# Macaron block: block-quantized gated FFN, causal attention, second gated FFN

A Trainium2 kernel in raw Bass, and a series of changes to it. Each change is traced through the code, then its result is given.

The kernel runs three phases over `x_sb`, which holds the whole input in SBUF: a half-weighted gated FFN, causal attention, and a second FFN, in the order `PHASES = (0, ATTENTION, NP)`. In the FFN phases VectorE computes layer-norm statistics, Pool finishes the reciprocal root and the block scales, ScalarE applies activations and evacuates PSUM, and TensorE transposes and multiplies fp16 high and low parts. Activations are quantized in blocks of `BL = 16`, with per-block scales split into two fp16 halves such as `hsh` and `hsl`. Most working buffers are carved from one `arena` tensor, whose offsets are reused between phases. All ordering is by hand: most steps increment a counting semaphore of their own once per trip, and readers wait for the trip's count, directly or through a later step's semaphore.

## The inputs

The reference program's inputs, by name, type and shape:

~~~text
L0_attn_x: float32 [4, 2048, 256]
L0_attn_Wq: float32 [256, 256]
L0_attn_Wk: float32 [256, 256]
L0_attn_Wv: float32 [256, 256]
L0_ffn_w_gate: float32 [704, 256]
L0_ffn_w_up: float32 [704, 256]
L0_ffn_w_down: float32 [256, 704]
~~~

## The kernel

This version passes the check below. Parts that the changes do not touch are left out, as marked.

~~~python
import concourse.bass as bass
from concourse import mybir
from contextlib import ExitStack
def macaron_block_kernel(nc, x_in, wq_in, wk_in, wv_in, wg_in, wu_in, wd_in, out):
    f32, f16, bf16, i32 = mybir.dt.float32, mybir.dt.float16, mybir.dt.bfloat16, mybir.dt.int32
    ALU, ACT, AX = mybir.AluOpType, mybir.ActivationFunctionType, mybir.AxisListType
    RMAX = bass.bass_isa.ReduceOp.max
    P = 128
    B, T, D = x_in.shape
    F = wg_in.shape[0]
    NT = B * T // P
    TB = T // P
    NP = NT // 2
    BL = 16
    XB, HB = D // BL, F // BL
    KT = D // P
    FT, FR = F // P, F % P
    WR = 8
    WP = F // WR
    GT = 4
    NG = TB // GT
    GW = GT * P
    HF = F // 2
    LN_EPS = 1e-5
    SCALE_MIN = 1e-12
    SIXTH = 1.0 / 6.0
    NUDGE = 1.0 + 3.0 * 2.0 ** -23
    MAGIC = 2.0 ** 22
    MAGIC_MIN = 1.25 * MAGIC
    SPLIT9 = 2.0 ** 15 + 1.0
    EXP_BITS = 0x7F800000
    INV_BITS = 0x7F000000
    X_UP, H_UP, W_UP = 2.0 ** 10, 2.0 ** 12, 2.0 ** 13
    H_INV_BITS = INV_BITS + (12 << 23) - 2 ** 31
    Y_UP = 2.0 ** 6
    P_LN = 15.0 * 0.6931471805599453
    NEG = -3.0e38
    W_MIN, M_MIN = 2.0 ** -100, 2.0 ** -60
    ATTENTION = -1
    PHASES = (0, ATTENTION, NP)
    GU_ORDER = [(m, kt, pl) for m in range(2) for kt in range(KT) for pl in range(2)]
    WD_HI, WD_LO, WD_MIX, WD_HI_SHIFTED = 0, FT, 2 * FT, 2 * FT + 2
    WD_COLS = [(0, P * m) for m in range(FT)] + [(1, P * m) for m in range(FT)] + [(0, P * FT), (1, P * FT)] + [
        (0, FR + P * m) for m in range(FT)]
    DN_EV = -(-len(WD_COLS) // 4)
    DOWN_STEPS = [(m, w + m) for m in range(FT) for w in (WD_HI, WD_LO)] + [(FT, WD_MIX), (FT, WD_MIX + 1)] + [
        (FT + 1 + m, WD_HI_SHIFTED + m) for m in range(FT)]
    ctx = ExitStack()
    with ctx:
        def sb(name, shape, dt):
            return ctx.enter_context(nc.sbuf_tensor(name, shape, dt))
        def sem(name):
            return ctx.enter_context(nc.semaphore(name))
        x_sb = sb("x_sb", [P, NT * D], f32)
        wguT = sb("wguT", [P, KT, 2, 2 * F], f16)
        wdT = sb("wdT", [P, 3 * FT + 2, D], f16)
        m_sb = sb("m_sb", [P, KT, 2, D], f16)
        wv_sb = sb("wv_sb", [P, KT, 2, D], f16)
        id16 = sb("id16", [P, P], f16)
        id32 = sb("id32", [P, P], f32)
        mask = sb("mask", [P, P], f32)
        cst = sb("cst", [P, 8], f32)
        half_neg = sb("half_neg", [P, GT], f32)
        eps_col = sb("eps_col", [P, GT], f32)
        split9 = sb("split9", [P, HB], f32)
        x_up = sb("x_up", [P, GT], f32)
        C_G, C_U, C_D, C_V, C_M = range(5)
        ARENA = 29 * 1024
        arena = sb("arena", [P, ARENA], f32)
        at = [0]
        def carve(cols, dt=f32):
            words = cols if dt in (f32, i32) else (cols + 1) // 2
            words += -words % 8
            v = arena[:, at[0]:at[0] + words]
            at[0] += words
            assert at[0] <= ARENA, at[0]
            return (v if dt == f32 else v.bitcast(dt))[:, 0:cols]
        xst = carve(2 * 6)
        xmv = carve(4)
        xve = carve(2)
        xr = carve(2)
        xz = carve(2 * D)
        xam = carve(2 * XB)
        xsn = carve(2 * XB)
        xri = carve(2 * XB)
        xsp = carve(2 * XB)
        xsa = carve(2 * XB)
        xsd = carve(2 * XB)
        xsh = carve(2 * XB, f16)
        xsl = carve(2 * XB, f16)
        xy = carve(2 * D)
        xe = carve(2 * D, bf16)
        xt = carve(2 * D)
        xg = carve(2 * D, f16)
        xq = carve(2 * 2 * D, f16)
        xT = [carve(2 * 2 * KT * P, f16) for _ in range(2)]
        x_end = at[0]
        sg = [carve(F) for _ in range(2)]
        h = [carve(F) for _ in range(2)]
# ... lines 100 to 104 left out
        hT = [carve(2 * F, f16) for _ in range(2)]
        ham = [carve(HB) for _ in range(2)]
        hsn = [carve(HB) for _ in range(2)]
        hri = [carve(HB) for _ in range(2)]
        hs = [carve(HB) for _ in range(2)]
        hsp = [carve(HB) for _ in range(2)]
        hsa = [carve(HB) for _ in range(2)]
        hsd = [carve(HB) for _ in range(2)]
        hsh = [carve(HB, f16) for _ in range(2)]
        hsl = [carve(HB, f16) for _ in range(2)]
        hmx = [carve(1) for _ in range(2)]
        hpw = [carve(1) for _ in range(4)]
        hin = [carve(1) for _ in range(2)]
        hfc = [carve(1) for _ in range(2)]
        at[0] = x_end
# ... lines 120 to 124 left out
        FW = F + FR
        phl = [carve(2 * WR * D, f16) for _ in range(2)] + [carve(2 * 2 * FW, f16)]
        NBW = [WR * XB, WR * XB, 2 * HB]
# ... lines 128 to 140 left out
        NS = TB // GT + 1
        zst = carve(GT * 6)
        zmv = carve(GT * 2)
        zve = carve(GT)
        zrs = carve(GT)
        zru = carve(GT)
        zf = carve(GT * D)
        zq = [carve(GT * D, f16) for _ in range(2)]
# ... lines 149 to 156 left out
        ps = ctx.enter_context(nc.psum_tensor("ps", [P, 8, 512], f32))
# ... lines 158 to 165 left out
        ld_w = [sem(f"loaded_{n}") for n in ("gate", "up", "down", "q", "k", "v")]
        ld_x = [sem(f"loaded_x{b}") for b in range(B)]
        consts_made = sem("consts_made")
        id_zeroed = sem("id_zeroed")
# ... lines 170 to 177 left out
        v_hi, w_floor, m_floor = sem("wv_hi"), sem("w_floor"), sem("m_floor")
        x_bn, x_stat, x_ve, x_rstd, x_z, x_amax, x_sn, x_rin, x_y, x_e, x_t, x_g, x_sp, x_sa, x_sd, x_sh, x_sl, x_q = (
            sem("x_" + n) for n in ("bn", "stats", "var_eps", "rstd", "z", "amax", "nudged", "rin", "y", "e", "t", "g",
                                    "sp", "sa", "sd", "shi", "slo", "q"))
        x_tr, x_T = sem("x_transposed"), sem("x_T_ready")
        g_mm, u_mm = sem("gate_product"), sem("up_product")
        h_silu, h_h, h_amax, h_sn, h_rin, h_mx, h_pw, h_in = (
            sem("h_" + n) for n in ("silu", "h", "amax", "nudged", "rin", "max", "pow", "inv"))
        h_y, h_e, h_t, h_g, h_s, h_sp, h_sa, h_sd, h_sh, h_sl, h_q = (
            sem("h_" + n) for n in ("y", "e", "t", "g", "s", "sp", "sa", "sd", "shi", "slo", "q"))
        h_tr, h_T, d_mm, h_fc, res = sem("h_transposed"), sem("h_T_ready"), sem("down_product"), sem("res_factor"), sem("res_added")
        z_bn, z_stat, z_ve, z_rs, z_ru, z_z, z_hi, z_lo = (
            sem("z_" + n) for n in ("bn", "stats", "var_eps", "rstd", "rstd_up", "z", "hi", "lo"))
        aux_mm, aux_hi, aux_lo = sem("aux_product"), sem("aux_hi"), sem("aux_lo")
# ... lines 192 to 197 left out
        def blocks(v, tiles, n):
            return v.rearrange("p (t j b) -> p t b j", t=tiles, j=BL)
        def w_views(m):
            if m < 2:
                src = raw[m][0:WP, :].rearrange("p (r b j) -> p r b j", r=WR, j=BL)
                hl = phl[m][0:WP, :].rearrange("p (l r j b) -> p l r b j", l=2, r=WR, j=BL)
            else:
                src = raw[2].rearrange("p (t b j) -> p t b j", t=2, j=BL)
                hl = phl[2].rearrange("p (l t f) -> p l t f", l=2, t=2)[:, :, :, 0:F].rearrange(
                    "p l t (j b) -> p l t b j", j=BL)
            return src, hl[:, 0], hl[:, 1]
        def col(v, c, rows=P):
            return v[0:rows, c:c + 1]
        def has_next(i, last):
            return not (last and i // GT == NG - 1)
        def fills(last):
            order = []
            for i in range(TB + 1):
                if i < TB and i % GT == 0 and has_next(i, last):
                    order += [("z", i, k) for k in range(KT)]
                if i:
                    order += [("p", i - 1, c) for c in range((i - 1) // GT + 1)]
            return order
        NFILL = len(fills(False))
        NCHUNK = sum(i // GT + 1 for i in range(TB))
        def chunks_before(i):
            return sum(k // GT + 1 for k in range(i))
        def key_slot(c, i):
            return NS - 1 if c == 0 and i < GT else c
        def next_slot(i):
            nxt = i // GT + 1
            return (NS - 1, 0) if nxt == NG else (nxt, nxt % 2)
        x_dram = x_in.rearrange("b (t p) d -> b p t d", p=P)
        o_dram = out.rearrange("b (t p) d -> b p t d", p=P)
        block = ctx.enter_context(nc.Block())
        @block.sync
        def _(sp):
            sp.dma_start(raw[0][0:WP, :], wg_in.rearrange("(p r) k -> p (r k)", r=WR)).then_inc(ld_w[0], 16)
            sp.dma_start(raw[1][0:WP, :], wu_in.rearrange("(p r) k -> p (r k)", r=WR)).then_inc(ld_w[1], 16)
            sp.dma_start(raw[2].rearrange("p (t k) -> p t k", t=2),
                         wd_in.rearrange("(t p) k -> p t k", p=P)).then_inc(ld_w[2], 16)
            for n, (dst, src) in enumerate(((wq_raw, wq_in), (wk_raw, wk_in), (wv_raw, wv_in))):
                sp.dma_start(dst.rearrange("p (t k) -> p t k", t=KT),
                             src.rearrange("(t p) k -> p t k", p=P)).then_inc(ld_w[3 + n], 16)
            for b in range(B):
                sp.dma_start(x_sb[:, b * TB * D:(b + 1) * TB * D].rearrange("p (t d) -> p t d", d=D),
                             x_dram[b]).then_inc(ld_x[b], 16)
            if ATTENTION in PHASES:
                for b in range(B):
                    sp.wait_ge(aux_lo, (4 * b + 1) * GT)
                    if b:
                        sp.wait_ge(pv_chunk, b * NCHUNK)
                    for k in range(KT):
                        sp.dma_start(zT[:, k, :, 0:GW], zT[:, k, :, (NS - 1) * GW:NS * GW]).then_inc(keys_copied, 16)
                    sp.dma_start(vs[:, 0:GT, :, :], vs[:, (NS - 1) * GT:NS * GT, :, :]).then_inc(keys_copied, 16)
            for b in range(B):
                sp.wait_ge(res, NT + (b + 1) * TB)
                sp.dma_start(o_dram[b], x_sb[:, b * TB * D:(b + 1) * TB * D].rearrange("p (t d) -> p t d", d=D)
                             ).then_inc(stored, 16)
            sp.wait_ge(stored, 16 * B)
        def pool_x_rstd(q):
            nc.gpsimd.wait_ge(x_stat, q + 1)
            nc.gpsimd.tensor_tensor(xve, xmv.rearrange("p (t c) -> p t c", c=2)[:, :, 1], eps_col[:, 0:2],
                                    ALU.add).then_inc(x_ve, 1)
            nc.gpsimd.wait_ge(x_ve, q + 1)
            nc.gpsimd.tensor_tensor(xr, xve, half_neg[:, 0:2], ALU.pow).then_inc(x_rstd, 1)
        def pool_x_scale(q):
            g = nc.gpsimd
            g.wait_ge(x_rin, q + 1)
            g.tensor_tensor(blocks(xy, 2, XB), blocks(xz, 2, XB),
                            xri.rearrange("p (t b) -> p t b", t=2).unsqueeze(3).to_broadcast([P, 2, XB, BL]),
                            ALU.mult).then_inc(x_y, 1)
            g.tensor_scalar(xsp, xam, -X_UP * SIXTH, -X_UP * SCALE_MIN, ALU.mult, ALU.min).then_inc(x_sp, 1)
            g.wait_ge(x_sp, q + 1)
            g.tensor_tensor(xsa, xsp, split9[:, 0:2 * XB], ALU.mult).then_inc(x_sa, 1)
            g.wait_ge(x_sa, q + 1)
            g.tensor_tensor(xsd, xsa, xsp, ALU.subtract).then_inc(x_sd, 1)
            g.wait_ge(x_sd, q + 1)
            g.tensor_tensor(xsh, xsa, xsd, ALU.subtract).then_inc(x_sh, 1)
            g.wait_ge(x_sh, q + 1)
            g.tensor_tensor(xsl, xsp, xsh, ALU.subtract).then_inc(x_sl, 1)
        def pool_h(n, u):
            g = nc.gpsimd
            g.wait_ge(h_rin, n + 1)
            g.tensor_tensor(blocks(hy[u], 1, HB), blocks(h[u], 1, HB),
                            hri[u].unsqueeze(1).unsqueeze(3).to_broadcast([P, 1, HB, BL]), ALU.mult).then_inc(h_y, 1)
            g.tensor_scalar(hs[u], ham[u], SIXTH, SCALE_MIN, ALU.mult, ALU.max).then_inc(h_s, 1)
            g.wait_ge(h_s, n + 1)
            g.wait_ge(h_in, n + 1)
            g.tensor_tensor(hsp[u], hs[u], hin[u].to_broadcast([P, HB]), ALU.mult).then_inc(h_sp, 1)
            g.wait_ge(h_sp, n + 1)
            g.tensor_tensor(hsa[u], hsp[u], split9[:, 0:HB], ALU.mult).then_inc(h_sa, 1)
            g.wait_ge(h_sa, n + 1)
            g.tensor_tensor(hsd[u], hsa[u], hsp[u], ALU.subtract).then_inc(h_sd, 1)
            g.wait_ge(h_sd, n + 1)
            g.tensor_tensor(hsh[u], hsa[u], hsd[u], ALU.subtract).then_inc(h_sh, 1)
            g.wait_ge(h_sh, n + 1)
            g.tensor_tensor(hsl[u], hsp[u], hsh[u], ALU.subtract).then_inc(h_sl, 1)
        def pool_z_rstd(g):
            nc.gpsimd.wait_ge(z_stat, g + 1)
            nc.gpsimd.tensor_tensor(zve, zmv.rearrange("p (t c) -> p t c", c=2)[:, :, 1], eps_col[:],
                                    ALU.add).then_inc(z_ve, 1)
            nc.gpsimd.wait_ge(z_ve, g + 1)
            nc.gpsimd.tensor_tensor(zrs, zve, half_neg[:, 0:GT], ALU.pow).then_inc(z_rs, 1)
            nc.gpsimd.wait_ge(z_rs, g + 1)
            nc.gpsimd.tensor_tensor(zru, zrs, x_up[:], ALU.mult).then_inc(z_ru, 1)
        def pool_pair(gp, x23=True, x1=True):
            pool_h(2 * gp, 0)
            if x23:
                pool_x_scale(gp + 2)
            pool_h(2 * gp + 1, 1)
            if x1:
                pool_x_rstd(gp + 3)
        @block.gpsimd
        def _(pool):
            g = nc.gpsimd
            g.memset(am, 0.0)
            g.memset(half_neg[:], -0.5)
            g.memset(eps_col[:], LN_EPS)
            g.memset(split9[:], SPLIT9)
            g.memset(x_up[:], X_UP)
            g.memset(id16[:], 0.0)
            g.memset(id32[:], 0.0)
            g.memset(mask[:], 0.0).then_inc(id_zeroed, 1)
            pool.wait_ge(id_zeroed, 1)
            for v in (id16[:], id32[:]):
                g.affine_select(out=v, in_=v, compare_op=ALU.not_equal, fill=1.0, base=0, pattern=[[-1, P]],
                                channel_multiplier=1)
            g.affine_select(out=mask[:], in_=mask[:], compare_op=ALU.is_ge, fill=NEG, base=0, pattern=[[-1, P]],
                            channel_multiplier=1).then_inc(consts_made, 1)
            pool.wait_ge(w_col, 4)
            g.partition_all_reduce(gam, am, P, RMAX).then_inc(w_gmax, 1)
            pool.wait_ge(m_amax, 1)
            g.partition_all_reduce(mgm, mam, P, RMAX).then_inc(m_gmax, 1)
            for first in PHASES:
                if first == ATTENTION:
                    pool_z_rstd(0)
                    pool_z_rstd(1)
                    with pool.Fori(0, B * NG - 2) as i:
                        pool_z_rstd(i + 2)
                    continue
                for q in range(2):
                    pool_x_rstd(first + q)
                    pool_x_scale(first + q)
                pool_x_rstd(first + 2)
                with pool.Fori(0, NP - 3) as i:
                    pool_pair(i + first)
                pool_pair(first + NP - 3, x1=False)
                pool_pair(first + NP - 2, x23=False, x1=False)
                pool_pair(first + NP - 1, x23=False, x1=False)
        def act_x_e(q):
            nc.scalar.wait_ge(x_y, q + 1)
            if not isinstance(q, int) or q >= 1:
                nc.scalar.wait_ge(x_g, q)
            nc.scalar.activation(xe, xy, ACT.Abs, scale=MAGIC).then_inc(x_e, 1)
        def act_x_T(q, par):
            nc.scalar.wait_ge(x_tr, q + 1)
            if not isinstance(q, int) or q >= 2:
                nc.scalar.wait_ge(g_mm, 2 * q - 2)
                nc.scalar.wait_ge(u_mm, 2 * q - 2)
            nc.scalar.activation(xT[par], ps_xT, ACT.Copy).then_inc(x_T, 1)
        def act_silu(n, u, first):
            nc.scalar.wait_ge(g_mm, n + 1)
            if not first:
                nc.scalar.wait_ge(h_h, n - 1)
            nc.scalar.activation(sg[u].rearrange("p (a c) -> p a c", a=2), ps_gate, ACT.Silu,
                                 scale=cst[:, C_G:C_G + 1]).then_inc(h_silu, 1)
        def act_h_T(n, u):
            nc.scalar.wait_ge(h_tr, n + 1)
            nc.scalar.activation(hT[u], ps_hT[:, 0:2 * F], ACT.Copy).then_inc(h_T, 1)
        def act_h_e(n, u):
            nc.scalar.wait_ge(h_y, n + 1)
            nc.scalar.activation(he[u], hy[u], ACT.Abs, scale=MAGIC).then_inc(h_e, 1)
# ... lines 371 to 382 left out
        def act_z_hi(g):
            nc.scalar.wait_ge(z_z, g + 1)
            nc.scalar.activation(zq[0], zf, ACT.Copy).then_inc(z_hi, 1)
        def aux_dst(u, slot, par):
            if u < KT:
                return [yT[par][:, u, pl, :] for pl in range(2)]
            t = slot * GT + 2 * (u - KT)
            return [vs[:, t:t + 2, pl, :] for pl in range(2)]
        def aux_src(u):
            return ps_a if u < KT else ps_a.rearrange("p (t d) -> p t d", d=D)
        def act_aux_hi(a, u, slot, par):
            nc.scalar.wait_ge(aux_mm, a + 1)
            nc.scalar.activation(aux_dst(u, slot, par)[0], aux_src(u), ACT.Copy, scale=Y_UP / (X_UP * W_UP)
                                 ).then_inc(aux_hi, 1)
        def act_prob(q, i):
            k, w = i % 2, (i + 1) * P
            nc.scalar.wait_ge(s_bias, q + 1)
            nc.scalar.activation(prob[:, 0:w], ps_s[:, 0:w], ACT.Exp, bias=sbias, scale=cst[:, C_M:C_M + 1],
                                 accum_out=rsum[k]).then_inc(p_exp, 1)
            nc.scalar.wait_ge(p_exp, q + 1)
            nc.scalar.activation(pq[k][0][:, 0:w], prob[:, 0:w], ACT.Copy).then_inc(p_hi, 1)
        def act_batch(b, last):
            for i in range(TB):
                g = b * NG + i // GT
                act_prob(b * TB + i, i)
                if has_next(i, last):
                    act_aux_hi((g + 1) * GT + i % GT, i % GT, *next_slot(i))
                if i % GT == 1 and not (last and i // GT >= NG - 2):
                    act_z_hi(g + 2)
        def act_attention(act):
            act_z_hi(0)
            for u in range(GT):
                act_aux_hi(u, u, NS - 1, 0)
            act_z_hi(1)
            with act.Fori(0, B - 1) as b:
                act_batch(b, False)
            act_batch(B - 1, True)
# ... lines 420 to 435 left out
                for v in range(2):
                    i = nc.scalar.activation(dstv[:, v], srcv[:, v], ACT.Copy)
                i.then_inc(w_ev, 1)
            for e in range(DN_EV):
                act.wait_ge(w_tr, len(GU_ORDER) + e + 1)
                k = min(4, len(WD_COLS) - 4 * e)
                nc.scalar.activation(wdT[:, 4 * e:4 * e + k, :].rearrange("p k n -> p (k n)"),
                                     ps[:, e % 2, :].bitcast(f16)[:, 0:k * D], ACT.Copy).then_inc(w_ev, 1)
            for first in PHASES:
                if first == ATTENTION:
                    act_attention(act)
                    continue
                for q in range(2):
                    act_x_e(first + q)
                    if q == 0:
                        act_x_T(first, 0)
                act_pair(first, 1, first=True)
                with act.Fori(0, (NP - 4) // 2) as i:
                    act_pair(i * 2 + (first + 1), 0)
                    act_pair(i * 2 + (first + 2), 1)
                act_pair(first + NP - 3, 0)
                act_pair(first + NP - 2, 1, x23=False)
                act_pair(first + NP - 1, 0, x23=False, xt_next=False)
                n = 2 * (first + NP)
                act_h_T(n - 2, 0)
                act_h_e(n - 1, 1)
                act_h_T(n - 1, 1)
        V = nc.vector
        def dve_x_stats(q, xcol):
            for t in range(2):
                i = V.bn_stats(xst[:, 6 * t:6 * t + 6], x_sb[:, bass.ds(xcol + t * D, D)])
            i.then_inc(x_bn, 1)
        def dve_x_aggr(q):
            V.wait_ge(ld_x[B - 1], 16)
            V.wait_ge(x_bn, q + 1)
            if not isinstance(q, int) or q >= 1:
                V.wait_ge(x_ve, q)
            for t in range(2):
                i = V.bn_aggr(xmv[:, 2 * t:2 * t + 2], xst[:, 6 * t:6 * t + 6])
            i.then_inc(x_stat, 1)
        def dve_x_z(q, xcol):
            V.wait_ge(x_rstd, q + 1)
            if not isinstance(q, int) or q >= 1:
                V.wait_ge(x_y, q)
            for t in range(2):
                i = V.tensor_scalar(blocks(xz[:, t * D:(t + 1) * D], 1, XB)[:, 0],
                                    x_sb[:, bass.ds(xcol + t * D, D)].rearrange("p (b j) -> p b j", j=BL),
                                    col(xmv, 2 * t), col(xr, t), ALU.subtract, ALU.mult)
            i.then_inc(x_z, 1)
        def dve_x_amax(q):
            V.wait_ge(x_z, q + 1)
            if not isinstance(q, int) or q >= 1:
                V.wait_ge(x_sp, q)
            V.tensor_reduce(xam.rearrange("p (t b) -> p t b", t=2), blocks(xz, 2, XB), axis=AX.X, op=ALU.max,
                            apply_absolute_value=True).then_inc(x_amax, 1)
        def dve_x_nudged(q):
            V.wait_ge(x_amax, q + 1)
            V.tensor_scalar(xsn, xam, SIXTH * NUDGE, SCALE_MIN * NUDGE, ALU.mult, ALU.max).then_inc(x_sn, 1)
        def dve_x_rin(q):
            V.wait_ge(x_sn, q + 1)
            V.reciprocal(xri, xsn).then_inc(x_rin, 1)
        def dve_x_t(q):
            V.wait_ge(x_e, q + 1)
            V.scalar_tensor_tensor(xt, xe, MAGIC_MIN, xy, ALU.max, ALU.add).then_inc(x_t, 1)
        def dve_x_g(q):
            V.wait_ge(x_t, q + 1)
            V.scalar_tensor_tensor(xg, xe, MAGIC_MIN, xt, ALU.max, ALU.subtract).then_inc(x_g, 1)
        def dve_x_q(q, pl):
            if pl == 0:
                V.wait_ge(x_g, q + 1)
                V.wait_ge(x_sl, q + 1)
                if not isinstance(q, int) or q >= 1:
                    V.wait_ge(x_tr, q)
            s = (xsh, xsl)[pl].rearrange("p (t b) -> p t b", t=2)
            for t in range(2):
                i = V.tensor_tensor(xq[:, (2 * t + pl) * D:(2 * t + pl + 1) * D].rearrange("p (j b) -> p j b", j=BL),
                                    xg[:, t * D:(t + 1) * D].rearrange("p (j b) -> p j b", j=BL),
                                    s[:, t, :].unsqueeze(1).to_broadcast([P, BL, XB]), ALU.mult)
            if pl == 1:
                i.then_inc(x_q, 1)
        def dve_h(n, u, first):
            V.wait_ge(u_mm, n + 1)
            V.wait_ge(h_silu, n + 1)
            if not first:
                V.wait_ge(h_y, n - 1)
            V.scalar_tensor_tensor(h[u].rearrange("p (a c) -> p a c", a=2), ps_up, cst[:, C_U:C_U + 1],
                                   sg[u].rearrange("p (a c) -> p a c", a=2), ALU.mult, ALU.mult).then_inc(h_h, 1)
        def dve_h_amax(n, u):
            V.wait_ge(h_h, n + 1)
            V.tensor_reduce(ham[u].unsqueeze(1), blocks(h[u], 1, HB), axis=AX.X, op=ALU.max,
                            apply_absolute_value=True).then_inc(h_amax, 1)
        def dve_h_nudged(n, u):
            V.wait_ge(h_amax, n + 1)
            V.tensor_scalar(hsn[u], ham[u], SIXTH * NUDGE, SCALE_MIN * NUDGE, ALU.mult, ALU.max).then_inc(h_sn, 1)
        def dve_h_rin(n, u):
            V.wait_ge(h_sn, n + 1)
            V.reciprocal(hri[u], hsn[u]).then_inc(h_rin, 1)
        def dve_h_max(n, u):
            V.tensor_reduce(hmx[u], hsn[u], axis=AX.X, op=ALU.max).then_inc(h_mx, 1)
        def dve_h_pow(n, u, w):
            V.wait_ge(h_mx, n + 1)
            V.tensor_scalar(hpw[w].bitcast(i32), hmx[u].bitcast(i32), EXP_BITS, None, ALU.bitwise_and
                            ).then_inc(h_pw, 1)
        def dve_h_inv(n, u, w):
            V.wait_ge(h_pw, n + 1)
            V.tensor_scalar(hin[u].bitcast(i32), hpw[w].bitcast(i32), -1, H_INV_BITS, ALU.mult, ALU.add
                            ).then_inc(h_in, 1)
        def dve_h_t(n, u):
            V.wait_ge(h_e, n + 1)
            V.scalar_tensor_tensor(ht[u], he[u], MAGIC_MIN, hy[u], ALU.max, ALU.add).then_inc(h_t, 1)
        def dve_h_g(n, u):
            V.wait_ge(h_t, n + 1)
            V.scalar_tensor_tensor(hg[u], he[u], MAGIC_MIN, ht[u], ALU.max, ALU.subtract).then_inc(h_g, 1)
        def dve_h_q(n, u, pl, first):
            if pl == 0:
                V.wait_ge(h_g, n + 1)
                V.wait_ge(h_sl, n + 1)
                if not first:
                    V.wait_ge(h_tr, n - 1)
            i = V.tensor_tensor(hq[u][:, pl * F:(pl + 1) * F].rearrange("p (j b) -> p j b", j=BL),
                                hg[u].rearrange("p (j b) -> p j b", j=BL),
                                (hsh, hsl)[pl][u].unsqueeze(1).to_broadcast([P, BL, HB]), ALU.mult)
            if pl == 1:
                i.then_inc(h_q, 1)
        def dve_res_factor(n, u, w):
            V.tensor_scalar(hfc[u], hpw[w], cst[:, C_D:C_D + 1], None, ALU.mult).then_inc(h_fc, 1)
        def dve_res(n, xcol, u):
            V.wait_ge(d_mm, n + 1)
            V.wait_ge(h_fc, n + 1)
            xs = x_sb[:, bass.ds(xcol, D)]
            V.scalar_tensor_tensor(xs, ps_dn, hfc[u], xs, ALU.mult, ALU.add).then_inc(res, 1)
        def dve_pair(gp, p, first=False, x23=True, x1=True):
            for u in range(2):
                n, v = 2 * gp + u, 1 - u
                prev = not (first and u == 0)
                dve_h(n, u, first)
                if prev:
                    dve_h_t(n - 1, v)
                dve_h_amax(n, u)
# ... lines 575 to 583 left out
                w = n_slot(gp, u)
                dve_h_pow(n, u, w)
                if u == 0 and x23:
                    dve_x_z(gp + 2, (p + 2) * (2 * D))
                if u == 1 and x23:
                    dve_x_t(gp + 2)
                dve_h_inv(n, u, w)
                if u == 0 and x23:
                    dve_x_amax(gp + 2)
                if u == 1 and x1:
                    dve_x_stats(gp + 3, (p + 3) * (2 * D))
                if not first:
                    dve_res_factor(n - 2, u, n_slot(gp, u, back=1))
                if u == 0 and x23:
                    dve_x_nudged(gp + 2)
                if u == 1 and x23:
                    dve_x_g(gp + 2)
                if not first:
                    dve_res(n - 2, (p * 2 + (u - 2)) * D, u)
                if u == 0 and x23:
                    dve_x_rin(gp + 2)
                if u == 1 and x23:
                    dve_x_q(gp + 2, 0)
                    dve_x_q(gp + 2, 1)
                if u == 1 and x1:
                    dve_x_aggr(gp + 3)
        slot_parity = [0]
        def n_slot(gp, u, back=0):
            return (2 * (slot_parity[0] + back) + u) % 4
        def dve_z_stats(g, col):
            for t in range(GT):
                i = V.bn_stats(zst[:, 6 * t:6 * t + 6], x_sb[:, bass.ds(col + t * D, D)])
            i.then_inc(z_bn, 1)
            V.wait_ge(ld_x[B - 1], 16)
            V.wait_ge(z_bn, g + 1)
            if not isinstance(g, int) or g >= 1:
                V.wait_ge(z_ve, g)
            for t in range(GT):
                i = V.bn_aggr(zmv[:, 2 * t:2 * t + 2], zst[:, 6 * t:6 * t + 6])
            i.then_inc(z_stat, 1)
        def dve_z(g, col):
            V.wait_ge(z_ru, g + 1)
            if not isinstance(g, int) or g >= 1:
                V.wait_ge(z_hi, g)
                V.wait_ge(z_lo, g)
            for t in range(GT):
                i = V.tensor_scalar(zf[:, t * D:(t + 1) * D], x_sb[:, bass.ds(col + t * D, D)], zmv[:, 2 * t:2 * t + 1],
                                    zru[:, t:t + 1], ALU.subtract, ALU.mult)
            i.then_inc(z_z, 1)
        def dve_z_lo(g):
            V.wait_ge(z_hi, g + 1)
            V.tensor_tensor(zq[1], zf, zq[0], ALU.subtract).then_inc(z_lo, 1)
        def dve_z_T(k, fill, bank, slot):
            V.wait_ge(t_full, fill + 1)
            V.tensor_copy(zT[:, k, :, slot * GW:(slot + 1) * GW], ps_t[bank].rearrange("p (l c) -> p l c", l=2)
                          ).then_inc(t_read, 1)
        def dve_aux_lo(a, u, slot, par):
            V.wait_ge(aux_hi, a + 1)
            hi, lo = aux_dst(u, slot, par)
            V.scalar_tensor_tensor(lo, aux_src(u), Y_UP / (X_UP * W_UP), hi, ALU.mult, ALU.subtract
                                   ).then_inc(aux_lo, 1)
        def dve_softmax(q, i):
            w = (i + 1) * P
            V.wait_ge(s_mm, q + 1)
            V.tensor_tensor(ps_s[:, w - P:w], ps_s[:, w - P:w], mask[:], ALU.add).then_inc(s_mask, 1)
            V.wait_ge(s_mask, q + 1)
            V.tensor_reduce(smax, ps_s[:, 0:w], axis=AX.X, op=ALU.max, negate=True).then_inc(s_max, 1)
            V.wait_ge(s_max, q + 1)
            V.tensor_scalar(sbias, smax, cst[:, C_M:C_M + 1], P_LN, ALU.mult, ALU.add).then_inc(s_bias, 1)
        def dve_p_lo(q, i):
            k, w = i % 2, (i + 1) * P
            V.wait_ge(p_hi, q + 1)
            V.tensor_tensor(pq[k][1][:, 0:w], prob[:, 0:w], pq[k][0][:, 0:w], ALU.subtract).then_inc(p_lo, 1)
        def dve_p_T(fill, par, bank, chunk, idx):
            V.wait_ge(t_full, fill + 1)
            if idx >= 2:
                V.wait_ge(pv_chunk, chunk - 1)
            V.tensor_copy(pT[par], ps_t[bank]).then_inc(t_read, 1)
        def dve_attention_add(q, i, chunks, col):
            V.reciprocal(rrec, rsum[i % 2]).then_inc(o_rec, 1)
            V.wait_ge(o_rec, q + 1)
            V.tensor_scalar(ofac, rrec, cst[:, C_V:C_V + 1], None, ALU.mult).then_inc(o_fac, 1)
            V.wait_ge(o_fac, q + 1)
            V.wait_ge(pv_chunk, chunks)
            xs = x_sb[:, bass.ds(col, D)]
            V.scalar_tensor_tensor(xs, ps_o, ofac, xs, ALU.mult, ALU.add).then_inc(o_add, 1)
        def dve_batch(b, last):
            order = fills(last)
# ... lines 672 to 710 left out
        def _(dve):
# ... lines 712 to 723 left out
            dve.wait_ge(w_gmax, 1)
            V.tensor_scalar(gam, gam, W_MIN, None, ALU.max).then_inc(w_floor, 1)
            dve.wait_ge(w_floor, 1)
            V.tensor_scalar(gpw.bitcast(i32), gam.bitcast(i32), EXP_BITS, None, ALU.bitwise_and).then_inc(w_pow, 1)
            dve.wait_ge(w_pow, 1)
            V.tensor_scalar(gin.bitcast(i32), gpw.bitcast(i32), -1, INV_BITS, ALU.mult, ALU.add).then_inc(w_inv, 1)
            for c, f in ((C_G, 1.0 / (X_UP * W_UP)), (C_U, 1.0 / (X_UP * W_UP)), (C_D, 0.5 / (H_UP * W_UP)),
                         (C_V, 1.0 / Y_UP)):
                V.tensor_scalar(cst[:, c:c + 1], gpw[:, c:c + 1], f, None, ALU.mult)
            dve.wait_ge(w_inv, 1)
            V.tensor_scalar(gup, gin, W_UP, None, ALU.mult)
            V.tensor_scalar(gnu, gin, -W_UP, None, ALU.mult).then_inc(w_cst, 1)
            dve.wait_ge(w_cst, 1)
            wv_hi, wv_lo = (wv_sb[:, :, l, :] for l in range(2))
            wvr = wv_raw.rearrange("p (t k) -> p t k", t=KT)
            V.tensor_scalar(wv_hi, wvr, gup[:, 3:4], None, ALU.mult).then_inc(v_hi, 1)
            for m in range(3):
                rows = WP if m < 2 else P
# ... lines 742 to 745 left out
                dve.wait_ge(w_small, 3 * m + 2)
                V.tensor_scalar(bsp[m][r], bs[m][r], gnu[r, m:m + 1], None, ALU.mult).then_inc(w_small, 1)
                V.reciprocal(bri[m][r], bsn[m][r]).then_inc(w_rin, 1)
                dve.wait_ge(w_rin, m + 1)
                row = raw[m][r].rearrange("p (b j) -> p b j", j=BL)
                V.tensor_tensor(row, row, bri[m][r].unsqueeze(2).to_broadcast([rows, nb, BL]), ALU.mult
                                ).then_inc(w_y, 1)
                if m == 0:
# ... lines 754 to 756 left out
                e, g = pe_[r, 0:nb * BL], pg[r, 0:nb * BL]
                V.scalar_tensor_tensor(raw[m][r], e, MAGIC_MIN, raw[m][r], ALU.max, ALU.add).then_inc(w_t, 1)
                dve.wait_ge(w_t, m + 1)
                V.scalar_tensor_tensor(g, e, MAGIC_MIN, raw[m][r], ALU.max, ALU.subtract).then_inc(w_ng, 1)
                dve.wait_ge(w_ng, m + 1)
                dve.wait_ge(w_small, 3 * m + 3)
                V.tensor_tensor(row, g.rearrange("p (b j) -> p b j", j=BL),
                                bsp[m][r].unsqueeze(2).to_broadcast([rows, nb, BL]), ALU.mult).then_inc(w_q32, 1)
                dve.wait_ge(w_hi, m + 1)
                src, hi, lo = w_views(m)
# ... lines 767 to 775 left out
            dve.wait_ge(m_gmax, 1)
            V.tensor_scalar(mgm, mgm, M_MIN, None, ALU.max).then_inc(m_floor, 1)
            dve.wait_ge(m_floor, 1)
            V.tensor_scalar(mpw.bitcast(i32), mgm.bitcast(i32), EXP_BITS, None, ALU.bitwise_and).then_inc(m_pow, 1)
            dve.wait_ge(m_pow, 1)
            V.tensor_scalar(min_.bitcast(i32), mpw.bitcast(i32), -1, INV_BITS, ALU.mult, ALU.add).then_inc(m_inv, 1)
            V.tensor_scalar(cst[:, C_M:C_M + 1], mpw, 1.0 / (X_UP * Y_UP) / D ** 0.5, None, ALU.mult)
            dve.wait_ge(m_inv, 1)
            V.tensor_scalar(mup, min_, W_UP, None, ALU.mult).then_inc(m_up, 1)
            dve.wait_ge(m_up, 1)
            m_ps = ps[:, 4, :].rearrange("p (t k) -> p t k", t=KT)
            V.tensor_scalar(m_sb[:, :, 0, :], m_ps, mup, None, ALU.mult).then_inc(m_hi, 1)
            dve.wait_ge(m_hi, 1)
            V.scalar_tensor_tensor(m_sb[:, :, 1, :], m_ps, mup, m_sb[:, :, 0, :], ALU.mult, ALU.subtract
                                   ).then_inc(m_lo, 1)
            for first in PHASES:
# ... lines 792 to 794 left out
                if first == 0:
                    for b in range(B):
                        dve.wait_ge(ld_x[b], 16)
                else:
                    dve.wait_ge(o_add, NT)
# ... lines 800 to 833 left out
        def pe_x_T(q):
            nc.tensor.wait_ge(x_q, q + 1)
            if not isinstance(q, int) or q >= 1:
                nc.tensor.wait_ge(x_T, q)
            for c in range(2 * 2 * KT):
                i = nc.tensor.transpose(ps_xT[:, c * P:(c + 1) * P], xq[:, c * P:(c + 1) * P], id16[:])
            i.then_inc(x_tr, 1)
        def pe_h_T(n, u):
            nc.tensor.wait_ge(h_q, n + 1)
            if not isinstance(n, int) or n >= 1:
                nc.tensor.wait_ge(h_T, n)
            for c in range(2 * F // P):
                i = nc.tensor.transpose(ps_hT[:, c * P:(c + 1) * P], hq[u][:, c * P:(c + 1) * P], id16[:])
            i.then_inc(h_tr, 1)
        def pe_down(n, u):
            nc.tensor.wait_ge(h_T, n + 1)
            if not isinstance(n, int) or n >= 1:
                nc.tensor.wait_ge(res, n)
            for s, (c, w) in enumerate(DOWN_STEPS):
                i = nc.tensor.matmul(ps_dn, hT[u][:, c * P:(c + 1) * P], wdT[:, w, :], start=(s == 0),
                                     stop=(s == len(DOWN_STEPS) - 1))
            i.then_inc(d_mm, 1)
# ... lines 856 to 872 left out
        def gate_up(par, u, which):
            pst = (ps_gate, ps_up)[which]
            xv = xT[par].rearrange("p (t l k c) -> p t l k c", t=2, l=2, k=KT)
            for a in range(2):
                lo = which * F + a * HF
                steps = [(kt, xl, wl) for kt in range(KT) for xl, wl in ((0, 0), (0, 1), (1, 0))]
                for s, (kt, xl, wl) in enumerate(steps):
                    i = nc.tensor.matmul(pst[:, a, :], xv[:, u, xl, kt, :], wguT[:, kt, wl, lo:lo + HF],
                                         start=(s == 0), stop=(s == len(steps) - 1))
            return i
# ... lines 883 to 893 left out
        PASSES = ((0, 0), (0, 1), (1, 0))
# ... lines 895 to 909 left out
        def pe_scores(q, i):
            y = yT[i // GT % 2]
            qc = i % GT * P
            for c in range(i // GT + 1):
                w = min((i + 1) * P - c * GW, GW)
                k0 = key_slot(c, i) * GW
                for s, (k, (yl, zl)) in enumerate((k, p) for k in range(KT) for p in PASSES):
                    m = nc.tensor.matmul(ps_s[:, c * GW:c * GW + w], y[:, k, yl, qc:qc + P], zT[:, k, zl, k0:k0 + w],
                                         start=(s == 0), stop=(s == KT * 3 - 1))
            m.then_inc(s_mm, 1)
        def pe_prob_T(i, c, bank):
            n = min(GT, i + 1 - c * GT)
            for pl in range(2):
                for k in range(n):
                    t = nc.tensor.transpose(ps_t[bank][:, pl * GW + k * P:pl * GW + (k + 1) * P],
                                            pq[i % 2][pl][:, (c * GT + k) * P:(c * GT + k + 1) * P], id16[:])
            return t
        def pe_pv(i, c, par):
            n = min(GT, i + 1 - c * GT)
            for k in range(n):
                vt = key_slot(c, i) * GT + k
                for s, (pl, vl) in enumerate(PASSES):
                    m = nc.tensor.matmul(ps_o, pT[par][:, pl * GW + k * P:pl * GW + (k + 1) * P], vs[:, vt, vl, :],
                                         start=(c == 0 and k == 0 and s == 0),
                                         stop=(c == i // GT and k == n - 1 and s == 2))
            return m
# ... lines 936 to 972 left out
        def pe_attention(pe):
            for k in range(KT):
                pe_z_T(0, k, k, k).then_inc(t_full, 1)
            pe.wait_ge(t_read, KT)
            for u in range(GT):
                pe_aux(u, u, NS - 1)
            with pe.Fori(0, B - 1) as b:
                pe_batch(b, False)
            pe_batch(B - 1, True)
# ... lines 982 to 1036 left out
_INS = ["L0_attn_x", "L0_attn_Wq", "L0_attn_Wk", "L0_attn_Wv", "L0_ffn_w_gate", "L0_ffn_w_up", "L0_ffn_w_down"]
def kernel(**inputs):
# ... lines 1039 to 1044 left out
    for name in _INS:
        a = _np.ascontiguousarray(inputs[name])
        arrays[f"in_{name}_dram"] = a
        args.append(nc.dram_tensor(f"in_{name}_dram", a.shape, _mybir.dt.from_np(a.dtype), kind="ExternalInput").ap())
    out = nc.dram_tensor("out_0_dram", inputs["L0_attn_x"].shape, _mybir.dt.float32, kind="ExternalOutput").ap()
# ... lines 1050 to 1053 left out
~~~

## The check

Each version is built for the chip and then run in the instruction-level simulator with its race detector on. The run must end, and the outputs must be finite and agree with the reference within bounds. A version can fail by a data race (a PSUM bank conflict among them), a semaphore race, a deadlock, NaN or inf, wrong values, a read of memory that it has not written, or a refusal by the build. The simulator fills memory that was never written with NaN and refuses most reads of bytes that still belong to an earlier tile.

## Change 1, to the kernel above

~~~diff
--- before.py
+++ after.py
@@ -614,7 +614,6 @@
             for t in range(GT):
                 i = V.bn_stats(zst[:, 6 * t:6 * t + 6], x_sb[:, bass.ds(col + t * D, D)])
             i.then_inc(z_bn, 1)
-            V.wait_ge(ld_x[B - 1], 16)
             V.wait_ge(z_bn, g + 1)
             if not isinstance(g, int) or g >= 1:
                 V.wait_ge(z_ve, g)
~~~

The change removes the wait on `ld_x[B - 1]` that stood between the `bn_stats` and `bn_aggr` loops of `dve_z_stats`. Two things are to be checked: whether every read of `x_sb` in `dve_z_stats` is ordered behind all the input loads, and whether the waits on `z_bn` and `z_ve` order `bn_aggr` behind the writes of `zst` and the Pool engine's reads of `zmv`.

Each batch's slice of `x_sb` is loaded by one `dma_start` that carries `.then_inc(ld_x[b], 16)`, on a semaphore of its own. In the pass with `first == 0` VectorE meets `dve.wait_ge(ld_x[b], 16)` for every `b` in `range(B)`. The z statistics feed `pool_z_rstd`, which Pool runs only under `if first == ATTENTION`, the second entry of `PHASES`. The Trainium skill (DMA: Bandwidth & Descriptors) states that the full 16 means all data landed. The removed line also stood below the `bn_stats` loop, so it never gated that call's own reads. All loads precede them.

Per group, `GT` = 4 `bn_stats` write the 24 columns of `zst`, and the fourth carries `i.then_inc(z_bn, 1)`. VectorE's queue is strict FIFO, so count `g + 1` covers all four, and `V.wait_ge(z_bn, g + 1)` still stands before `bn_aggr`. Pool's add into `zve` is its read of `zmv` and increments `z_ve` once per group. `V.wait_ge(z_ve, g)` therefore covers groups 0 to `g - 1`, and group 0 has no earlier group to protect.

Verdict: it passes the check.

Result: the version passed the check.

## Change 2, on top of change 1

~~~diff
--- before.py
+++ after.py
@@ -62,6 +62,7 @@
         cst = sb("cst", [P, 8], f32)
         half_neg = sb("half_neg", [P, GT], f32)
         eps_col = sb("eps_col", [P, GT], f32)
+        wait_holder = sb("wait_holder", [P, 1], f32)
         split9 = sb("split9", [P, HB], f32)
         x_up = sb("x_up", [P, GT], f32)
         C_G, C_U, C_D, C_V, C_M = range(5)
@@ -284,9 +285,9 @@
             g.tensor_scalar(hs[u], ham[u], SIXTH, SCALE_MIN, ALU.mult, ALU.max).then_inc(h_s, 1)
             g.wait_ge(h_s, n + 1)
             g.wait_ge(h_in, n + 1)
-            g.tensor_tensor(hsp[u], hs[u], hin[u].to_broadcast([P, HB]), ALU.mult).then_inc(h_sp, 1)
+            g.tensor_scalar(hsp[u], hs[u], hin[u], -H_UP, ALU.mult, ALU.mult).then_inc(h_sp, 1)
             g.wait_ge(h_sp, n + 1)
-            g.tensor_tensor(hsa[u], hsp[u], split9[:, 0:HB], ALU.mult).then_inc(h_sa, 1)
+            g.tensor_scalar(hsa[u], hsp[u], SPLIT9, 1.0, ALU.mult, ALU.mult).then_inc(h_sa, 1)
             g.wait_ge(h_sa, n + 1)
             g.tensor_tensor(hsd[u], hsa[u], hsp[u], ALU.subtract).then_inc(h_sd, 1)
             g.wait_ge(h_sd, n + 1)
@@ -466,10 +467,10 @@
                 i = V.bn_stats(xst[:, 6 * t:6 * t + 6], x_sb[:, bass.ds(xcol + t * D, D)])
             i.then_inc(x_bn, 1)
         def dve_x_aggr(q):
-            V.wait_ge(ld_x[B - 1], 16)
             V.wait_ge(x_bn, q + 1)
             if not isinstance(q, int) or q >= 1:
                 V.wait_ge(x_ve, q)
+            V.memset(wait_holder[:], 0.0)
             for t in range(2):
                 i = V.bn_aggr(xmv[:, 2 * t:2 * t + 2], xst[:, 6 * t:6 * t + 6])
             i.then_inc(x_stat, 1)
@@ -617,6 +618,7 @@
             V.wait_ge(z_bn, g + 1)
             if not isinstance(g, int) or g >= 1:
                 V.wait_ge(z_ve, g)
+            V.memset(wait_holder[:], 0.0)
             for t in range(GT):
                 i = V.bn_aggr(zmv[:, 2 * t:2 * t + 2], zst[:, 6 * t:6 * t + 6])
             i.then_inc(z_stat, 1)
~~~

The change rewrites two steps of `pool_h` as `tensor_scalar`, drops the `ld_x` wait in `dve_x_aggr`, and puts a memset of `wait_holder` before each `bn_aggr` loop. Two things are to be checked: whether `x_sb` is fully loaded before the statistics read it, and whether `hin`, built with `H_INV_BITS`, and the immediate `-H_UP` together give `hsp` its intended scale and sign.

The Vector queue runs `dve.wait_ge(ld_x[b], 16)` for every `b` under `if first == 0:`, and each load raises its own `ld_x[b]` by 16. The dropped wait named only `ld_x[B - 1]` and stood after `bn_stats`, in `dve_x_aggr`. The loads stay ordered before the statistics, and `wait_holder` is a tensor of its own.

`H_INV_BITS` is `INV_BITS + (12 << 23) - 2 ** 31`. For `hpw` equal to 1.0, exponent field 127, `dve_h_inv` yields field 254 + 12 - 127 = 139 with the sign bit set, so `hin` is -4096. In general `hin` is already `-H_UP` divided by `hpw`. The new line multiplies by `-H_UP` again, so `hsp` is 2^24 times `hs / hpw`.

`hpw` is the power of two at or below the row's largest `hsn`, so that block's `hs / hpw` is about 1 or more and its `hsp` about 16777216 or more. `hsa` and `hsd` hold this in fp32, but `hsh` is `carve(HB, f16)`, and fp16 ends at 65504. The write of `hsh` is not finite. The sign of `hsp` is wrong too, which would carry into later products.

Verdict: it produces NaN or inf.

Result: the version produced NaN or inf.

~~~text
NonfiniteError: arena has 5632 nonfinite elements, 100%
~~~

## Change 3, on top of change 1

~~~diff
--- before.py
+++ after.py
@@ -31,7 +31,6 @@
     EXP_BITS = 0x7F800000
     INV_BITS = 0x7F000000
     X_UP, H_UP, W_UP = 2.0 ** 10, 2.0 ** 12, 2.0 ** 13
-    H_INV_BITS = INV_BITS + (12 << 23) - 2 ** 31
     Y_UP = 2.0 ** 6
     P_LN = 15.0 * 0.6931471805599453
     NEG = -3.0e38
@@ -60,10 +59,7 @@
         id32 = sb("id32", [P, P], f32)
         mask = sb("mask", [P, P], f32)
         cst = sb("cst", [P, 8], f32)
-        half_neg = sb("half_neg", [P, GT], f32)
-        eps_col = sb("eps_col", [P, GT], f32)
-        split9 = sb("split9", [P, HB], f32)
-        x_up = sb("x_up", [P, GT], f32)
+        half_neg = sb("half_neg", [P, 4], f32)
         C_G, C_U, C_D, C_V, C_M = range(5)
         ARENA = 29 * 1024
         arena = sb("arena", [P, ARENA], f32)
@@ -257,7 +253,7 @@
             sp.wait_ge(stored, 16 * B)
         def pool_x_rstd(q):
             nc.gpsimd.wait_ge(x_stat, q + 1)
-            nc.gpsimd.tensor_tensor(xve, xmv.rearrange("p (t c) -> p t c", c=2)[:, :, 1], eps_col[:, 0:2],
+            nc.gpsimd.tensor_scalar(xve, xmv.rearrange("p (t c) -> p t c", c=2)[:, :, 1], LN_EPS, None,
                                     ALU.add).then_inc(x_ve, 1)
             nc.gpsimd.wait_ge(x_ve, q + 1)
             nc.gpsimd.tensor_tensor(xr, xve, half_neg[:, 0:2], ALU.pow).then_inc(x_rstd, 1)
@@ -269,7 +265,7 @@
                             ALU.mult).then_inc(x_y, 1)
             g.tensor_scalar(xsp, xam, -X_UP * SIXTH, -X_UP * SCALE_MIN, ALU.mult, ALU.min).then_inc(x_sp, 1)
             g.wait_ge(x_sp, q + 1)
-            g.tensor_tensor(xsa, xsp, split9[:, 0:2 * XB], ALU.mult).then_inc(x_sa, 1)
+            g.tensor_scalar(xsa, xsp, SPLIT9, 1.0, ALU.mult, ALU.mult).then_inc(x_sa, 1)
             g.wait_ge(x_sa, q + 1)
             g.tensor_tensor(xsd, xsa, xsp, ALU.subtract).then_inc(x_sd, 1)
             g.wait_ge(x_sd, q + 1)
@@ -284,9 +280,9 @@
             g.tensor_scalar(hs[u], ham[u], SIXTH, SCALE_MIN, ALU.mult, ALU.max).then_inc(h_s, 1)
             g.wait_ge(h_s, n + 1)
             g.wait_ge(h_in, n + 1)
-            g.tensor_tensor(hsp[u], hs[u], hin[u].to_broadcast([P, HB]), ALU.mult).then_inc(h_sp, 1)
+            g.tensor_scalar(hsp[u], hs[u], hin[u], -H_UP, ALU.mult, ALU.mult).then_inc(h_sp, 1)
             g.wait_ge(h_sp, n + 1)
-            g.tensor_tensor(hsa[u], hsp[u], split9[:, 0:HB], ALU.mult).then_inc(h_sa, 1)
+            g.tensor_scalar(hsa[u], hsp[u], SPLIT9, 1.0, ALU.mult, ALU.mult).then_inc(h_sa, 1)
             g.wait_ge(h_sa, n + 1)
             g.tensor_tensor(hsd[u], hsa[u], hsp[u], ALU.subtract).then_inc(h_sd, 1)
             g.wait_ge(h_sd, n + 1)
@@ -295,12 +291,12 @@
             g.tensor_tensor(hsl[u], hsp[u], hsh[u], ALU.subtract).then_inc(h_sl, 1)
         def pool_z_rstd(g):
             nc.gpsimd.wait_ge(z_stat, g + 1)
-            nc.gpsimd.tensor_tensor(zve, zmv.rearrange("p (t c) -> p t c", c=2)[:, :, 1], eps_col[:],
+            nc.gpsimd.tensor_scalar(zve, zmv.rearrange("p (t c) -> p t c", c=2)[:, :, 1], LN_EPS, None,
                                     ALU.add).then_inc(z_ve, 1)
             nc.gpsimd.wait_ge(z_ve, g + 1)
             nc.gpsimd.tensor_tensor(zrs, zve, half_neg[:, 0:GT], ALU.pow).then_inc(z_rs, 1)
             nc.gpsimd.wait_ge(z_rs, g + 1)
-            nc.gpsimd.tensor_tensor(zru, zrs, x_up[:], ALU.mult).then_inc(z_ru, 1)
+            nc.gpsimd.tensor_scalar(zru, zrs, X_UP, 1.0, ALU.mult, ALU.mult).then_inc(z_ru, 1)
         def pool_pair(gp, x23=True, x1=True):
             pool_h(2 * gp, 0)
             if x23:
@@ -313,9 +309,6 @@
             g = nc.gpsimd
             g.memset(am, 0.0)
             g.memset(half_neg[:], -0.5)
-            g.memset(eps_col[:], LN_EPS)
-            g.memset(split9[:], SPLIT9)
-            g.memset(x_up[:], X_UP)
             g.memset(id16[:], 0.0)
             g.memset(id32[:], 0.0)
             g.memset(mask[:], 0.0).then_inc(id_zeroed, 1)
@@ -466,7 +459,6 @@
                 i = V.bn_stats(xst[:, 6 * t:6 * t + 6], x_sb[:, bass.ds(xcol + t * D, D)])
             i.then_inc(x_bn, 1)
         def dve_x_aggr(q):
-            V.wait_ge(ld_x[B - 1], 16)
             V.wait_ge(x_bn, q + 1)
             if not isinstance(q, int) or q >= 1:
                 V.wait_ge(x_ve, q)
@@ -538,7 +530,7 @@
                             ).then_inc(h_pw, 1)
         def dve_h_inv(n, u, w):
             V.wait_ge(h_pw, n + 1)
-            V.tensor_scalar(hin[u].bitcast(i32), hpw[w].bitcast(i32), -1, H_INV_BITS, ALU.mult, ALU.add
+            V.tensor_scalar(hin[u].bitcast(i32), hpw[w].bitcast(i32), -1, INV_BITS, ALU.mult, ALU.add
                             ).then_inc(h_in, 1)
         def dve_h_t(n, u):
             V.wait_ge(h_e, n + 1)
~~~

The change replaces the `eps_col`, `split9` and `x_up` operands with immediates, moves the factor `-H_UP` from `dve_h_inv` into `pool_h`, and drops the `ld_x` wait in `dve_x_aggr`. Two things are to be checked: whether `hin` from `INV_BITS`, multiplied by `-H_UP`, leaves `hsp` at the same value, and whether `x_bn` and `x_ve` suffice to order `bn_aggr` in `dve_x_aggr`.

`INV_BITS` is 0x7F000000, which is 254 << 23. With `hpw` at exponent field e, `dve_h_inv` now writes field 254 - e with a positive sign, so `hin` is exactly 1 / `hpw`; at e = 127 it is 1.0. The old constant gave field 266 - e and a set sign bit, that is -4096 / `hpw`. `pool_h` now computes `hs` times `hin`, then times `-H_UP` = -4096. All these factors are powers of two, so `hsp` keeps the same bits. The other immediates repeat the old fills: 1e-5, 32769 and 1024. Each printed reader of `eps_col`, `split9` and `x_up` is rewritten, and every `then_inc` stays.

In `dve_x_stats`, two `bn_stats` fill `xst`, and the second increments `x_bn` once; in `dve_x_aggr`, `V.wait_ge(x_bn, q + 1)` precedes `bn_aggr`. Pool's add into `xve` reads `xmv` and increments `x_ve`, so `V.wait_ge(x_ve, q)` covers the reads of pairs 0 to `q - 1`. `bn_aggr` touches only `xst` and `xmv`. The loads into `x_sb` were awaited for every `b` under `if first == 0:`.

Verdict: it passes the check.

Result: the version passed the check.

## Change 4, on top of change 1

~~~diff
--- before.py
+++ after.py
@@ -62,6 +62,7 @@
         cst = sb("cst", [P, 8], f32)
         half_neg = sb("half_neg", [P, GT], f32)
         eps_col = sb("eps_col", [P, GT], f32)
+        wait_holder = sb("wait_holder", [P, 1], f32)
         split9 = sb("split9", [P, HB], f32)
         x_up = sb("x_up", [P, GT], f32)
         C_G, C_U, C_D, C_V, C_M = range(5)
@@ -466,10 +467,10 @@
                 i = V.bn_stats(xst[:, 6 * t:6 * t + 6], x_sb[:, bass.ds(xcol + t * D, D)])
             i.then_inc(x_bn, 1)
         def dve_x_aggr(q):
-            V.wait_ge(ld_x[B - 1], 16)
             V.wait_ge(x_bn, q + 1)
             if not isinstance(q, int) or q >= 1:
                 V.wait_ge(x_ve, q)
+            V.memset(wait_holder[:], 0.0)
             for t in range(2):
                 i = V.bn_aggr(xmv[:, 2 * t:2 * t + 2], xst[:, 6 * t:6 * t + 6])
             i.then_inc(x_stat, 1)
@@ -614,9 +615,11 @@
             for t in range(GT):
                 i = V.bn_stats(zst[:, 6 * t:6 * t + 6], x_sb[:, bass.ds(col + t * D, D)])
             i.then_inc(z_bn, 1)
+            V.wait_ge(ld_x[B - 1], 16)
             V.wait_ge(z_bn, g + 1)
             if not isinstance(g, int) or g >= 1:
                 V.wait_ge(z_ve, g)
+            V.memset(wait_holder[:], 0.0)
             for t in range(GT):
                 i = V.bn_aggr(zmv[:, 2 * t:2 * t + 2], zst[:, 6 * t:6 * t + 6])
             i.then_inc(z_stat, 1)
~~~

The change drops the `ld_x` wait in `dve_x_aggr`, restores the one in `dve_z_stats`, and adds a memset of `wait_holder` before both `bn_aggr` loops. Two things are to be checked: whether the reads of `x_sb` in `dve_x_stats` are ordered behind the loads without that wait, and whether `bn_aggr` stays ordered behind `x_bn` and `x_ve` with the memset between.

`dve_x_stats` reads `x_sb` in its two `bn_stats`, while the dropped wait stood in `dve_x_aggr`, which consumes `xst` afterwards. It named only `ld_x[B - 1]`. The reads are gated elsewhere: under `if first == 0:` VectorE executes `dve.wait_ge(ld_x[b], 16)` for all `B` semaphores before the phase's work, and each `dma_start` into `x_sb` raises its own semaphore by the full 16. No load is outstanding when the statistics start. The wait put back in `dve_z_stats` asks for a count that this pass already reached, so it cannot block.

The second `bn_stats` of a pair carries `i.then_inc(x_bn, 1)`, and Pool's add from `xmv` into `xve` carries `then_inc(x_ve, 1)`. The waits for `q + 1` and `q` come before `V.memset(wait_holder[:], 0.0)`, and `bn_aggr` comes after it. VectorE is strict FIFO, so `bn_aggr` cannot start ahead of a memset that is held by these waits. The memset writes one column of its own tensor, which no printed line reads, so it brings no new dependency on `xst` or `xmv`.

Verdict: it passes the check.

Result: the version passed the check.

## Change 5, on top of change 4

~~~diff
--- before.py
+++ after.py
@@ -258,7 +258,7 @@
             sp.wait_ge(stored, 16 * B)
         def pool_x_rstd(q):
             nc.gpsimd.wait_ge(x_stat, q + 1)
-            nc.gpsimd.tensor_tensor(xve, xmv.rearrange("p (t c) -> p t c", c=2)[:, :, 1], eps_col[:, 0:2],
+            nc.gpsimd.tensor_scalar(xve, xmv.rearrange("p (t c) -> p t c", c=2)[:, :, 1], LN_EPS, None,
                                     ALU.add).then_inc(x_ve, 1)
             nc.gpsimd.wait_ge(x_ve, q + 1)
             nc.gpsimd.tensor_tensor(xr, xve, half_neg[:, 0:2], ALU.pow).then_inc(x_rstd, 1)
@@ -301,7 +301,7 @@
             nc.gpsimd.wait_ge(z_ve, g + 1)
             nc.gpsimd.tensor_tensor(zrs, zve, half_neg[:, 0:GT], ALU.pow).then_inc(z_rs, 1)
             nc.gpsimd.wait_ge(z_rs, g + 1)
-            nc.gpsimd.tensor_tensor(zru, zrs, x_up[:], ALU.mult).then_inc(z_ru, 1)
+            nc.gpsimd.tensor_scalar(zru, zrs, X_UP, 1.0, ALU.mult, ALU.mult).then_inc(z_ru, 1)
         def pool_pair(gp, x23=True, x1=True):
             pool_h(2 * gp, 0)
             if x23:
@@ -615,7 +615,6 @@
             for t in range(GT):
                 i = V.bn_stats(zst[:, 6 * t:6 * t + 6], x_sb[:, bass.ds(col + t * D, D)])
             i.then_inc(z_bn, 1)
-            V.wait_ge(ld_x[B - 1], 16)
             V.wait_ge(z_bn, g + 1)
             if not isinstance(g, int) or g >= 1:
                 V.wait_ge(z_ve, g)
~~~

The change gives `pool_x_rstd` and the last step of `pool_z_rstd` immediates in place of `eps_col` and `x_up`, and removes the `ld_x` wait from `dve_z_stats`. Two things are to be checked: whether the `tensor_scalar` forms write the same `xve` and `zru` as before, and whether the reads of `x_sb` in `dve_z_stats` are ordered behind every input load.

`eps_col` is filled by `g.memset(eps_col[:], LN_EPS)` and `x_up` by `g.memset(x_up[:], X_UP)`, both fp32 tensors. The new `pool_x_rstd` adds the immediate `LN_EPS` to the same columns of `xmv`, so each sum has the same fp32 operands. The new last step of `pool_z_rstd` multiplies `zrs` by 1024 and then by 1.0, both exact short of overflow, so `zru` is unchanged. `x_ve` and `z_ru` are still raised once per call. `eps_col[:]` is still read for `zve`, and `split9` in `pool_x_scale` and `pool_h`; their memsets remain, ahead of `pool.wait_ge(id_zeroed, 1)` on the same queue.

Each slice of `x_sb` has one load, which raises `ld_x[b]` by 16. The pass with `first == 0` holds VectorE at `dve.wait_ge(ld_x[b], 16)` for every `b`, and the z statistics serve the attention pass, which follows it in `PHASES`. The removed line named only the last batch and stood below the `bn_stats` reads. `V.wait_ge(z_bn, g + 1)` and `V.wait_ge(z_ve, g)` still guard `zst` and `zmv`.

Verdict: it passes the check.

Result: the version passed the check.
